# A change to a kernel

A Trainium2 kernel in raw Bass. Each change is traced through the code before it is run; then its result is given, and at the end why.

## The inputs

From the reference program:

~~~python
kernel_name = 'mk_adj_resnorm_d4_adj_r2_aa1e63'
~~~

The reference program's inputs, by name, type and shape:

~~~text
x: float32 [2048, 256]
adj: float32 [2048, 2048]
L0_gnn_W: float32 [8, 256, 32]
L0_gnn_b: float32 [8, 32]
L1_gnn_W: float32 [256, 1024]
L1_gnn_a: float32 [4, 512, 1]
L2_gnn_W1: float32 [512, 256]
L2_gnn_b1: float32 [256]
L2_gnn_W2: float32 [512, 256]
L2_gnn_b2: float32 [256]
L3_gnn_W: float32 [256, 256]
~~~

## The kernel

This version passes the check below. Parts that the changes do not touch are left out, as marked.

~~~python
import math
from contextlib import ExitStack
import concourse.bass as bass
from concourse import mybir
def graph_stack(nc, x_in, xt_in, adj_in, w0_in, b0_in, w1_in, a_in, w2a_in, b1_in, w2b_in, b2_in, w3_in, out):
    F32, F16, BF16 = mybir.dt.float32, mybir.dt.float16, mybir.dt.bfloat16
    ALU, ACT, AX = mybir.AluOpType, mybir.ActivationFunctionType, mybir.AxisListType
    P = 128
    N, D = x_in.shape
    T = N // P
    H, A2 = a_in.shape[0], a_in.shape[1]
    K2 = D // P
    R = 4
    CH = 2 * R * P
    BANKS = CH // P
    SLOTS = 4
    GROUPS = (N // CH) * H
    STEPS = GROUPS * T
    PW = D + 2
    WS = 64.0
    LCAP = 6 * math.log(2.0)
    SLOPE = 0.01
    EPS = 1e-5
    AHEAD = 3
    WARM = 28
    FRONT = 192
    POOL_LOWS = 6
    NL = 16
    LW = N // (NL // 2)
    JH = T // 2
    FIRST_LOADS = (0, 2, 1, 3)
    ctx = ExitStack()
    with ctx:
        def sb(name, shape, dt):
            return ctx.enter_context(nc.sbuf_tensor(name, shape, dt))
        def sem(name):
            return ctx.enter_context(nc.semaphore(name))
        adj = sb("adj", [P, T, N], BF16)
# ... lines 39 to 68 left out
        dis = sb("dis", [P, T], F32)
# ... lines 70 to 72 left out
        was = sb("was", [P, 2, K2, 2, H], F16)
        sd = sb("sd", [P, 2, H, T], F32)
# ... lines 75 to 82 left out
        ps = ctx.enter_context(nc.psum_tensor("ps", [P, 8, 512], F32))
        s_dram = nc.dram_tensor("s_scratch", [H, N], F32, kind="Internal").ap()
        def part(base, words, dt, text, **kw):
            v = base[:, words[0]:words[1]]
            if dt is not F32:
                v = v.bitcast(dt)
            return v.rearrange(text, **kw) if text else v
        LOW = D + 8
        PSET = T * (LOW + D) // 2
        pset = [part(arena, (s * PSET, (s + 1) * PSET), F16, "p (t f) -> p t f", t=T) for s in range(2)]
        own = part(arena, (2 * PSET, 2 * PSET + T * D), F32, "p (t f) -> p t f", t=T)
        hid = part(arena, (2 * PSET + T * D, 2 * PSET + 2 * T * D), F32, "p (t f) -> p t f", t=T)
        STAGES = 4
        SW = JH * LW
        stage = part(arena, (PSET, PSET + STAGES * SW), F32, "p (s w) -> p s w", s=STAGES)
# ... lines 98 to 102 left out
        VW = T * H * PW // 2
# ... lines 104 to 110 left out
        w2af = part(r_flat, (0, 4 * D), F32, "p (s k f) -> p k s f", s=2, k=K2)
        w2bf = part(r_flat, (4 * D, 8 * D), F32, "p (s k f) -> p k s f", s=2, k=K2)
        SROWS = H * T
        srow = r_flat[0:SROWS, 0:P]
        prod = part(a_flat, (2 * CH, 2 * CH + H * D), F32, "p (h f) -> p h f", h=H)
        xg = part(y[:, :, :].rearrange("p a f -> p (a f)"), (0, BANKS * D), F16, "p (s q f) -> p s q f", s=BANKS, q=2)
        sd_bank = ps[:, 7, 0:2 * H * T].rearrange("p (t c) -> p t c", t=T)
        xt = ring_hl[:, :, :, :].rearrange("p a b c -> p (a b c)").rearrange("p (t c) -> p t c", t=T)
        ld_x = [sem(f"ld_x{i}") for i in range(R)]
        ld_xt = [sem(f"ld_xt{i}") for i in range(6)]
        ld_adj = [sem(f"ld_adj{i}") for i in range(STAGES)]
        ld_w0 = [sem(f"ld_w0{i}") for i in range(K2)]
        ld_w3, ld_w1, ld_w2a, ld_w2b, ld_a, ld_b, ld_b12 = (sem(n) for n in (
            "ld_w3", "ld_w1", "ld_w2a", "ld_w2b", "ld_a", "ld_b", "ld_b12"))
        s_cast, s_cast_act = sem("s_cast"), sem("s_cast_act")
        s_id0, s_id, s_one, s_nh = sem("s_id0"), sem("s_id"), sem("s_one"), sem("s_nh")
# ... lines 127 to 129 left out
        s_xb = sem("s_xb")
        s_hi, s_lo = sem("s_hi"), sem("s_lo")
        s_warm = sem("s_warm")
        s_tc = [sem(f"s_tc{i}") for i in range(2)]
        s_accp, s_sump, s_vp = sem("s_accp"), sem("s_sump"), sem("s_vp")
        s_w, s_ph, s_c = sem("s_w"), sem("s_ph"), sem("s_c")
        s_acc, s_sum = sem("s_acc"), sem("s_sum")
        s_deg, s_degp, s_dis, s_disw = sem("s_deg"), sem("s_degp"), sem("s_dis"), sem("s_disw")
        s_u, s_v, s_h = sem("s_u"), sem("s_v"), sem("s_h")
        s_stat, s_aggr, s_ve, s_rstd, s_norm = (sem(n) for n in ("s_stat", "s_aggr", "s_ve", "s_rstd", "s_norm"))
        s_dmx, s_dmb, s_bias, s_shift, s_gam, s_ones = (sem(n) for n in (
            "s_dmx", "s_dmb", "s_bias", "s_shift", "s_gam", "s_ones"))
        s_ht, s_yh, s_yl = sem("s_ht"), sem("s_yh"), sem("s_yl")
        s_srow = sem("s_srow")
        s_idf, s_hs, s_turn, s_sr = sem("s_idf"), sem("s_hs"), sem("s_turn"), sem("s_sr")
        ld_rho = [sem(f"ld_rho{i}") for i in range(2)]
        s_dsel, s_dcol, s_cap, s_rx = sem("s_dsel"), sem("s_dcol"), sem("s_cap"), sem("s_rx")
        s_e, s_a, s_ah = sem("s_e"), sem("s_a"), sem("s_ah")
        s_al = sem("s_al")
        s_mm = sem("s_mm")
        s_z = sem("s_z")
        s_rd, s_ev, s_add = sem("s_rd"), sem("s_ev"), sem("s_add")
        s_out = sem("s_out")
        def tiles(eng, lo, hi, body):
            t = lo
            while t % R and t < hi:
                body(t, t % R)
                t += 1
            if hi - t > R:
                with eng.Fori(t // R, hi // R) as r:
                    for u in range(R):
                        body(r * R + u, u)
            else:
                for u in range(t, hi):
                    body(u, u % R)
        def groups(eng, body, after):
            body(0, 0, 0)
            with eng.Fori(0, H - 1) as c:
                body(c * 2 + 1, c, 1)
                body(c * 2 + 2, c + 1, 0)
            body(GROUPS - 1, H - 1, 1)
            after(GROUPS - 1)
        CHUNKS = [(0, 1), (1, 2), (2, 4), (4, 5), (5, 6)] + [(t, t + 2) for t in range(6, T, 2)]
        XT_LOADS = [(0, 1), (1, 4), (4, 6), (6, 8), (8, 12), (12, 16)]
        def xt_loaded(t):
            return ld_xt[next(n for n, (lo, hi) in enumerate(XT_LOADS) if lo <= t < hi)], 16
        def cast_done(n):
            if n < STAGES:
                return (s_cast_act if n % 2 else s_cast), n // 2 + 1
            return s_cast_act, n + 1 - STAGES // 2
        def cast_of(n):
            src = stage[:, n % STAGES, :].rearrange("p (j w) -> p j w", j=JH)
            return adj[:, (n % 2) * JH:(n % 2 + 1) * JH, (n // 2) * LW:(n // 2 + 1) * LW], src
        PLACES = {3: {5: [0], 6: [1, 2], 7: [3, 4], 8: [5, 6], **{t: [t - 2] for t in range(9, T)}},
                  4: {6: [0], 7: [1], 8: [2, 3], 9: [4], 10: [5], 11: [6, 7], 12: [8], 13: [9], 14: [10, 11], 15: [12]}}
        TAKES = {3: {5: [0], 6: [1, 2], 7: [3, 4], 8: [5, 6], **{t: [t - 2] for t in range(9, T)}},
                 4: {4: [0], 5: [1], 6: [2, 3], 7: [4], 9: [5], 10: [6, 7], 11: [8], 12: [9], 14: [10, 11], 15: [12]}}
        LEFT = {3: T - 2, 4: T - 3}
        TURN_OVER = T - 1
        def turned(k, t):
            return s_tc[t % 2], 16 * ((k - 1) * T // 2 + t // 2 + 1)
        def prep_bank(k, u):
            return ps[:, 4 + u, :]
        at = bass.ds
        w0r = w0_in.rearrange("(k p) h e -> p k (h e)", p=P)
        block = ctx.enter_context(nc.Block())
# ... lines 196 to 203 left out
            def load_adj(n):
                if n >= STAGES:
                    sp.wait_ge(*cast_done(n - STAGES))
                sp.dma_start(stage[:, n % STAGES, :], adj_n[n]).then_inc(ld_adj[n % STAGES], 16)
# ... lines 208 to 210 left out
            def load_x(r):
                sp.dma_start(x[:, r * R:(r + 1) * R, :], xr[:, r * R:(r + 1) * R, :]).then_inc(ld_x[r], 16)
# ... lines 213 to 243 left out
            def load_rho(h, q):
                sp.dma_start(rho[:, q, :], s_dram[at(h, 1), q * CH:(q + 1) * CH].partition_broadcast(P))\
                  .then_inc(ld_rho[q], 16)
# ... lines 247 to 266 left out
            def store(t, u):
                sp.wait_ge(s_norm, t + (3 * T + 1))
                sp.dma_start(out.rearrange("(t p) d -> t p d", p=P)[at(t, 1)].rearrange("a p d -> p (a d)"),
                             x[:, at(t, 1), :].rearrange("p a d -> p (a d)")).then_inc(s_out, 16)
            tiles(sp, 0, T, store)
            sp.wait_ge(s_out, 16 * T)
        LAST_BANKS = [*range(R, BANKS), *range(R)]
        prep_w = {0: w0, 2: w2a, 3: w2b, 4: w3}
        def tile_of(buf, t):
            return buf[:, at(t, 1), :].rearrange("p a f -> p (a f)")
        @block.scalar
        def _(act):
            act.dma_start(w0f[:, 0, :], w0r[:, 0, :]).then_inc(ld_w0[0], 16)
            def w0_hi(kk):
                act.wait_ge(ld_w0[kk], 16)
                nc.scalar.activation(w0[:, 0, kk, :], w0f[:, kk, :], ACT.Copy, scale=WS)\
                  .then_inc(s_wh if kk == K2 - 1 else s_w0h, 1)
            def split_hi(k, t, u, src, ready):
                ready(act)
                if k == 2 and t >= R:
                    act.wait_ge(*turned(2, t - R))
                nc.scalar.activation(xs[:, u, 0, :], tile_of(src, t), ACT.Copy).then_inc(s_hi, 1)
            def take_p(k, t, u):
                act.wait_ge(s_w, t + (k * T + 1))
                b = prep_bank(k, u)
                dst = pset[k % 2][:, at(t, 1), 0:D].rearrange("p a f -> p (a f)")
                src = b[:, D:2 * D] if k in (2, 3) else b[:, 0:D]
                if k == 4:
                    nc.scalar.activation(tile_of(own, t), src, ACT.Copy, scale=dis2w[:, at(t, 1)])
                nc.scalar.activation(dst, src, ACT.Copy, scale=disw[:, at(t, 1)] if k == 4 else 1 / WS)\
                  .then_inc(s_ph, 1)
            def joint(k, src, ready):
                for t in range(AHEAD, T + AHEAD + 1):
                    if t < T:
                        split_hi(k, t, t % R, src, lambda e: ready(e, t))
                    if t - AHEAD > 0:
                        take_p(k, t - AHEAD - 1, (t - AHEAD - 1) % R)
            def w1_hi(kk):
                act.wait_ge(ld_w1, 16)
                ins = nc.scalar.activation(w1[:, 0, kk, :], w1ff[:, kk, :], ACT.Copy, scale=WS)
                if kk == K2 - 1:
                    ins.then_inc(s_wh, 1)
            def turned_hi(lo, hi):
                act.wait_ge(*xt_loaded(lo))
                nc.scalar.activation(xt[:, lo:hi, 0:D], xts[:, lo:hi, :], ACT.Copy).then_inc(s_hi, hi - lo)
# ... lines 312 to 323 left out
            def cast_n(n):
                act.wait_ge(ld_adj[n % STAGES], (n // STAGES + 1) * 16)
                nc.scalar.activation(*cast_of(n), ACT.Copy).then_inc(s_cast_act, 1)
            def w2_hi():
                for buf, src, s in ((w2a, w2af, ld_w2a), (w2b, w2bf, ld_w2b)):
                    act.wait_ge(s, 16)
                    nc.scalar.activation(buf[:, 0, :, :].rearrange("p k (s f) -> p k s f", s=2), src, ACT.Copy,
                                         scale=WS).then_inc(s_wh, 1)
            def w3_hi():
                act.wait_ge(ld_w3, 16)
                nc.scalar.activation(w3[:, 0, :, :], w3f, ACT.Copy, scale=WS).then_inc(s_wh, 1)
            def was_hi():
                act.wait_ge(s_wa, 4 * K2)
                nc.scalar.activation(was[:, 0], wa[:, :, :, :], ACT.Copy, scale=WS).then_inc(s_wah, 1)
            def gat_hi(t):
                act.wait_ge(s_norm, t + 1)
                if t >= BANKS:
                    act.wait_ge(*turned(1, t - BANKS))
                nc.scalar.activation(xg[:, t % BANKS, 0, :], x[:, t, :], ACT.Copy).then_inc(s_hi, 1)
# ... lines 343 to 347 left out
            CAST = cast_n
# ... lines 349 to 354 left out
            def rho_exp(h, q):
                act.wait_ge(ld_rho[q], (h + 1) * 16)
                nc.scalar.activation(rho[:, q, :], rho[:, q, :], ACT.Exp, scale=-(1 - SLOPE),
                                     bias=capv[:, :]).then_inc(s_rx, 1)
            def value_hi(t, u):
                for half in range(2):
                    act.wait_ge(s_ht, t * 2 + (half + 1))
                    nc.scalar.activation(
                        val[0][:, at(t, 1), 2 * half:2 * half + 2, 0:D].rearrange("p a h f -> p (a h) f"),
                        ps[:, 2 * u + half, :].rearrange("p (h f) -> p h f", h=2), ACT.Copy, scale=1 / WS)\
                      .then_inc(s_yh, 1)
            for t in range(R - 1):
                value_hi(t, t)
            act.wait_ge(s_turn, 1)
            act.wait_ge(s_wl, 4)
            nc.scalar.activation(srow, ps[0:SROWS, 7, 0:P], ACT.Copy).then_inc(s_sr, 1)
            tiles(act, R - 1, T - 2 * R, value_hi)
            act.wait_ge(s_wl, 5)
# ... lines 373 to 377 left out
            def exp_adj(p, h, q, jt):
                if not (isinstance(p, int) and p == 0 and jt < SLOTS):
                    act.wait_ge(s_al, p * T + (jt + 1 - SLOTS))
                act.wait_ge(s_shift, H)
                nc.scalar.activation(ring_a[:, jt % SLOTS, :], adj[:, jt, q * CH:(q + 1) * CH], ACT.Exp,
                                     bias=shift[:, at(h, 1), jt]).then_inc(s_e, 1)
            def att_hi(p, jt):
                act.wait_ge(s_a, p * T + (jt + 1))
                if jt > 3:
                    act.wait_ge(s_mm, p * (T - 1) + (jt - 3))
                elif isinstance(p, int) and p == 0:
                    act.wait_ge(s_ht, 2 * R * (jt + 1))
                elif jt == 3:
                    act.wait_ge(s_z, p * BANKS)
                else:
                    act.wait_ge(s_mm, p * (T - 1) + (jt - 2))
                nc.scalar.activation(ring_hl[:, jt % SLOTS, 0], ring_a[:, jt % SLOTS], ACT.Copy).then_inc(s_ah, 1)
# ... lines 395 to 401 left out
            def scale_attention(p):
                for b in range(BANKS):
                    act.wait_ge(s_rd, p * BANKS + (b + 1))
                    nc.scalar.activation(y[:, b, :], ps[:, b, 0:D], ACT.Copy, scale=rden[:, b:b + 1]).then_inc(s_ev, 1)
            def group(p, h, q):
                first = isinstance(p, int) and p == 0
                for jt in range(T):
                    if first and jt < SLOTS:
                        continue
                    if jt == 4 and not first:
                        scale_attention(p - 1)
                    if jt == T - 1 and not first:
                        act.wait_ge(s_add, p * 32)
                    exp_adj(p, h, q, jt)
                    if jt > 0:
                        att_hi(p, jt - 1)
                    elif jt == 0:
                        att_hi(p - 1, T - 1)
                    if jt == 8 and not (isinstance(p, int) and p == GROUPS - 1):
                        rho_exp(h + q, 1 - q)
                    if jt == T - 1 and isinstance(p, int) and p == GROUPS - 1:
                        act.wait_ge(s_al, STEPS - SLOTS + 1)
                        for t in range(AHEAD):
                            split_hi(2, t, t, x, lambda e: e.wait_ge(s_norm, t + (T + 1)))
            groups(act, group, lambda p: att_hi(p, T - 1))
            joint(2, x, lambda e, t: e.wait_ge(s_norm, t + (T + 1)))
            for k in (3, 4):
                tiles(act, 0, T, lambda t, u: take_p(k, t, u))
        @block.tensor
        def _(pe):
            TERMS = [(0, 0), (0, 1), (1, 0)]
            def project(k, t, u):
                if k == 0 and isinstance(t, int) and t == 0:
                    pe.wait_ge(s_w0l, 1)
                if k > 0:
                    pe.wait_ge(*turned(k, t))
                else:
                    pe.wait_ge(s_lo, t + 1)
                if k == 2 and t < R:
                    pe.wait_ge(s_ev, BANKS * (GROUPS - 1) + 1 + t)
                elif k > 1 or (k == 0 and t >= R):
                    pe.wait_ge(s_c, t + (k * T + 1 - R))
                xtt = tile_of(xt, t)
                bank = prep_bank(k, u)
                def xpart(a, kk):
                    return xtt[:, (a * K2 + kk) * P:(a * K2 + kk + 1) * P]
                steps = [(a, b, kk) for kk in range(K2) for a, b in TERMS]
                if k == 1:
                    for n, (a, b, kk) in enumerate(steps):
                        ins = nc.tensor.matmul(sd_bank[:, t, :], xpart(a, kk),
                                               was[:, b, kk, :, :].rearrange("p s h -> p (s h)"),
                                               start=(n == 0), stop=(n == len(steps) - 1))
                    ins.then_inc(s_w, 1)
                    return
                w = prep_w[k]
                width = w.shape[3]
                for n, (a, b, kk) in enumerate(steps):
                    if k == 0 and isinstance(t, int) and t == 0 and n == len(TERMS):
                        pe.wait_ge(s_wl, 1)
                    ins = nc.tensor.matmul(bank[:, 0:width], xpart(a, kk), w[:, b, kk, :],
                                           start=(n == 0), stop=(n == len(steps) - 1))
                ins.then_inc(s_w, 1)
            def agg_step(a, k, it, bank, j, done):
                width = D + 1 if a == 0 else D
                pp = pset[k % 2]
                lhs = adj[:, j, at(it * P, P)]
                nc.tensor.matmul(ps[:, bank, 0:width], lhs, pp[:, j, 0:width], start=(j == 0), stop=False)
                ins = nc.tensor.matmul(ps[:, bank, 0:D], lhs, pp[:, j, LOW:LOW + D], start=False, stop=(j == T - 1))
                if done:
                    ins.then_inc(s_acc, 1)
            def group0(a, k, js):
                if 0 in js and len(js) > 1:
                    order = [(j, it) for it in range(R) for j in js]
                else:
                    order = [(j, it) for j in js for it in range(R)]
                for n, (j, it) in enumerate(order):
                    if n < len(js) or it == 0:
                        pe.wait_ge(s_c, k * T + j + 1)
                    if j == 0 and a > 0:
                        pe.wait_ge(s_sum, (a - 1) * T + T - R + it + 1)
                    agg_step(a, k, it, it, j, j == T - 1)
            def joint(k, a, due, ready=lambda j: None):
                j = 0
                for t in range(T):
                    project(k, t, t % R)
                    while j < due(t):
                        ready(j)
                        group0(a, k, [j])
                        j += 1
                while j < T:
                    ready(j)
                    group0(a, k, [j])
                    j += 1
            def last_tile():
                pe.wait_ge(s_sum, 4 * T - R)
                for b, lo, hi, done in ((R - 1, 0, FRONT, s_accp), (R, FRONT, D, s_acc)):
                    for j in range(T):
                        lhs = adj[:, j, (T - 1) * P:T * P]
                        for half, first in ((0, j == 0), (1, False)):
                            ins = nc.tensor.matmul(ps[:, b, lo:hi], lhs,
                                                   pset[0][:, j, LOW * half + lo:LOW * half + hi],
                                                   start=first, stop=(half == 1 and j == T - 1))
                    ins.then_inc(done, 1)
            def rest(a, knext, ready):
                k = (0, 2, 3, 4)[a]
                def one(t, u):
                    pe.wait_ge(s_sum, t + (a * T - R + 1))
                    for j in range(T):
                        if j % JH == 0:
                            ready(t, u, j // JH)
                        for n in PLACES[knext].get(t, []) if knext in PLACES and j == T - 2 else []:
                            project(knext, n, n % R)
                        agg_step(a, k, t, u, j, j == T - 1)
                one(R, 0)
                if knext in PLACES:
                    for t in range(R + 1, T):
                        one(t, t % R)
                else:
                    tiles(pe, R + 1, T if a < 3 else T - R, one)
                if a == 3:
                    for t in range(T - R, T - 1):
                        one(t, t % R)
                    last_tile()
            def tail(k, a):
                group0(a, k, range(0, 5))
                for n, t in enumerate(range(LEFT[k], T)):
                    project(k, t, t % R)
                    group0(a, k, range(5 + 4 * n, 9 + 4 * n if t < T - 1 else T))
            pe.wait_ge(s_warm, 1)
            for _ in range(WARM):
                nc.tensor.matmul(ps[:, 0, 0:P], warm, warm, start=True, stop=True)
            def columns_cast(j):
                if j == 0:
                    pe.wait_ge(s_one, 1)
                if j % JH == 0:
                    pe.wait_ge(*cast_done(STAGES // 2 + j // JH))
            joint(0, 0, lambda t: 0, columns_cast)
            def cast_ready(t, u, half):
                pe.wait_ge(s_cast_act, t + (half + 1 - u % 2 - STAGES // 2))
            rest(0, None, cast_ready)
            def values_half(t, u, half):
                xtt = tile_of(xt, t)
                if not (isinstance(t, int) and t < R):
                    pe.wait_ge(s_yl, t * 2 + (half + 1 - 2 * R))
                steps = [(a, b, kk) for kk in range(K2) for a, b in TERMS]
                for n, (a, b, kk) in enumerate(steps):
                    ins = nc.tensor.matmul(ps[:, 2 * u + half, :], xtt[:, (a * K2 + kk) * P:(a * K2 + kk + 1) * P],
                                           w1[:, b, kk, half * 512:(half + 1) * 512],
                                           start=(n == 0), stop=(n == len(steps) - 1))
                ins.then_inc(s_ht, 1)
            def values(t, u):
                for half in range(2):
                    values_half(t, u, half)
# ... lines 555 to 557 left out
            for n, share in enumerate(shares):
                for t in share:
                    project(1, t, t % R)
                if n < R:
                    pe.wait_ge(s_sum, T - R + n + 1)
                values_half(n // 2, n // 2, n % 2)
            project(1, T - 1, R - 1)
            values_half(3, 3, 0)
            pe.wait_ge(s_c, 2 * T)
            pe.wait_ge(s_idf, 1)
            nc.tensor.matmul(ps[0:SROWS, 7, 0:P], sd[:, 0, :, :].rearrange("p h t -> p (h t)"), ident_f[:, :],
                             start=True, stop=True).then_inc(s_turn, 1)
            pe.wait_ge(s_sr, 1)
            values_half(3, 3, 1)
            tiles(pe, R, T, values)
            pe.wait_ge(s_ones, 1)
            def group(p, h, q):
                first = isinstance(p, int) and p == 0
                for jt in range(T):
                    pe.wait_ge(s_al, p * T + (jt + 1))
                    for b in range(BANKS):
                        if isinstance(p, int) and p == GROUPS - 1 and jt == T - 1:
                            b = LAST_BANKS[b]
                        if jt == 0 and first:
                            pe.wait_ge(s_yl, 2 * T - 2 * R + b + 1)
                        if jt == 0 and not first:
                            pe.wait_ge(s_ev, p * BANKS + (b + 1 - BANKS))
                        hi = ring_hl[:, jt % SLOTS, 0, b * P:(b + 1) * P]
                        lo = ring_hl[:, jt % SLOTS, 1, b * P:(b + 1) * P]
                        v_hi, v_lo = (val[s][:, jt, at(h, 1), 0:D + 1 - s].rearrange("p a f -> p (a f)")
                                      for s in range(2))
                        acc = ps[:, b, 0:D + 1]
                        nc.tensor.matmul(acc, hi, v_hi, start=(jt == 0), stop=False)
                        nc.tensor.matmul(ps[:, b, 0:D], hi, v_lo, start=False, stop=False)
                        ins = nc.tensor.matmul(acc, lo, v_hi, start=False, stop=(jt == T - 1))
                        if jt == T - 1:
                            ins.then_inc(s_z, 1)
                    if jt < T - 1:
                        ins.then_inc(s_mm, 1)
            group(0, 0, 0)
            with pe.Fori(0, H - 1) as c:
                with pe.Fori(0, 2) as i:
                    group(c * 2 + i + 1, c + i, None)
            group(GROUPS - 1, H - 1, 1)
            pe.wait_ge(s_wl, 5)
            def attention_read(j):
                if j == 0:
                    pe.wait_ge(s_ev, BANKS * GROUPS)
            joint(2, 1, lambda t: t - 1, attention_read)
            rest(1, 3, lambda *_: None)
            tail(3, 2)
            rest(2, 4, lambda *_: None)
            tail(4, 3)
            rest(3, None, lambda *_: None)
        @block.vector
        def _(dve):
            def cast_n(n):
                dve.wait_ge(ld_adj[n % STAGES], (n // STAGES + 1) * 16)
                nc.vector.tensor_copy(*cast_of(n)).then_inc(s_cast, 1)
            def split_lo(k, t, u, src):
                dve.wait_ge(s_hi, t + (k * T + 1))
                nc.vector.tensor_sub(xs[:, u, 1, :], tile_of(src, t), xs[:, u, 0, :]).then_inc(s_lo, 1)
            def take(k, t, u):
                b = prep_bank(k, u)
                dve.wait_ge(s_ph, t + ((k - (k > 1)) * T + 1))
                hi = pset[k % 2][:, at(t, 1), 0:D].rearrange("p a f -> p (a f)")
                lo = pset[k % 2][:, at(t, 1), LOW:LOW + D].rearrange("p a f -> p (a f)")
                ot = tile_of(own, t)
                if k in (2, 3):
                    nc.vector.scalar_tensor_tensor(ot, b[:, 0:D], 1 / WS, b12[:, k - 2, :],
                                                   op0=ALU.mult, op1=ALU.add)
                src = b[:, D:2 * D] if k in (2, 3) else b[:, 0:D]
                nc.vector.scalar_tensor_tensor(lo, src, disw[:, at(t, 1)] if k == 4 else 1 / WS, hi,
                                               op0=ALU.mult, op1=ALU.subtract).then_inc(s_c, 1)
            def hold(s, value):
                dve.wait_ge(s, value)
                nc.vector.memset(held[:, :], 0.0)
            def statistics(l, slot):
                nc.vector.bn_stats(stat[:, slot, :], x[:, l - T, :]).then_inc(s_stat, 1)
                hold(s_stat, l + 1)
                nc.vector.bn_aggr(mv[:, slot, :], stat[:, slot, :]).then_inc(s_aggr, 1)
            def normalise(l, slot, xt_, src):
                dve.wait_ge(s_rstd, l + 1)
                nc.vector.tensor_scalar(xt_, src, mv[:, slot, 0:1], rstd[:, slot:slot + 1],
                                        ALU.subtract, ALU.mult).then_inc(s_norm, 1)
            def stages(a, k, t, u):
                q, l = t + a * T, t + (a - 2) * T
                acc, xt_, ot, ht_, tot = ps[:, u, 0:D], tile_of(x, t), tile_of(own, t), tile_of(hid, t), total[:, u, :]
                def first():
                    if a == 0:
                        dve.wait_ge(s_xb, t + 1)
                    dve.wait_ge(s_acc, q + 1)
                    if a == 0:
                        nc.vector.tensor_copy(deg[:, at(t, 1)], ps[:, u, D:D + 1]).then_inc(s_deg, 1)
                        nc.vector.tensor_tensor(tot, acc, xt_, ALU.add).then_inc(s_sum, 1)
                    elif a == 3:
                        nc.vector.scalar_tensor_tensor(ot, acc, dis[:, at(t, 1)], ot, op0=ALU.mult, op1=ALU.add)\
                          .then_inc(s_sum, 1)
                    else:
                        nc.vector.tensor_tensor(ht_ if a == 1 else ot, acc, ot, ALU.add).then_inc(s_sum, 1)
                def relu():
                    dve.wait_ge(s_sum, q + 1)
                    if a == 1:
                        nc.vector.tensor_scalar(ht_, ht_, 0.0, None, ALU.max).then_inc(s_h, 1)
                    elif a == 2:
                        nc.vector.scalar_tensor_tensor(ot, ot, 0.0, ht_, op0=ALU.max, op1=ALU.add).then_inc(s_u, 1)
                def residual():
                    if a == 2:
                        dve.wait_ge(s_u, t + 1)
                    else:
                        dve.wait_ge(s_sum, q + 1)
                    nc.vector.scalar_tensor_tensor(tot, ot, 0.0, xt_, op0=ALU.max, op1=ALU.add).then_inc(s_v, 1)
                def stats():
                    if a == 0:
                        dve.wait_ge(s_sum, q + 1)
                    else:
                        dve.wait_ge(s_v, l + 1)
                    nc.vector.bn_stats(stat[:, u, :], tot).then_inc(s_stat, 1)
                def aggregate_stats():
                    hold(s_stat, q + 1)
                    nc.vector.bn_aggr(mv[:, u, :], stat[:, u, :]).then_inc(s_aggr, 1)
                out_ = [first]
                if a in (1, 2):
                    out_.append(relu)
                if a > 1:
                    out_.append(residual)
                if a != 1:
                    out_ += [stats, aggregate_stats]
                late_ = [lambda: normalise(q, u, xt_, tot)] if a != 1 else []
                def split():
                    if t < R:
                        dve.wait_ge(*turned(k - 1, t + T - R))
                    else:
                        dve.wait_ge(*turned(k, t - R))
                    if a == 1:
                        dve.wait_ge(s_h, t + 1)
                        nc.vector.tensor_scalar(xs[:, u, 0, :], ht_, 0.0, None, ALU.max).then_inc(s_hi, 1)
                    else:
                        nc.vector.tensor_scalar(xs[:, u, 0, :], tot, mv[:, u, 0:1], rstd[:, u:u + 1],
                                                ALU.subtract, ALU.mult).then_inc(s_hi, 1)
                if k in (3, 4):
                    late_.append(split)
                return out_, late_
# ... lines 701 to 734 left out
                def one(t, u):
                    early, late_ = stages(a, k, t, u)[0], stages(a, k, t - 1, (u - 1) % R)[1]
                    if isinstance(t, int) and t == R:
                        late_ = []
                    if isinstance(t, int) and t in fill:
                        late_ += fill[t]
                    for n in range(max(len(early), len(late_))):
                        for st in early[n:n + 1] + late_[n:n + 1]:
                            st()
# ... lines 744 to 771 left out
            def sum_products(n):
                dve.wait_ge(s_prod, n + 1)
                heads = slice(2 * (n % 2), 2 * (n % 2) + 2)
                nc.vector.reduce_sum(wa[:, n // 4, n // 2 % 2, heads], prod[:, heads], axis=AX.X).then_inc(s_wa, 1)
            def turned_lo(lo, hi):
                dve.wait_ge(s_hi, hi)
                nc.vector.tensor_sub(xt[:, lo:hi, D:2 * D], xts[:, lo:hi, :], xt[:, lo:hi, 0:D]).then_inc(s_lo, hi - lo)
# ... lines 779 to 790 left out
            def weight_lo(n, buf, src, halves=range(K2)):
                dve.wait_ge(s_wh, n + 1)
                for kk in halves:
                    hi, lo = buf[:, 0, kk, :], buf[:, 1, kk, :]
                    if n in (2, 3):
                        hi, lo = (v.rearrange("p (s f) -> p s f", s=2) for v in (hi, lo))
                    ins = nc.vector.scalar_tensor_tensor(lo, src[:, kk], WS, hi, op0=ALU.mult, op1=ALU.subtract)
                if kk == K2 - 1:
                    ins.then_inc(s_wl, 1)
            def was_lo():
                dve.wait_ge(s_wah, 1)
                nc.vector.scalar_tensor_tensor(was[:, 1], wa[:, :, :, :], WS, was[:, 0],
                                               op0=ALU.mult, op1=ALU.subtract).then_inc(s_was, 1)
            fill = {t: [lambda t=t: sum_products(t - R)] for t in range(R, R + 4 * K2)}
            fill[8].append(lambda: weight_lo(1, w1, w1ff, [0]))
# ... lines 806 to 817 left out
            def value_lo(t, u):
                for half in range(2):
                    dve.wait_ge(s_yh, t * 2 + (half + 1))
                    hi, lo = (val[s][:, at(t, 1), 2 * half:2 * half + 2, 0:D].rearrange("p a h f -> p (a h) f")
                              for s in range(2))
                    nc.vector.scalar_tensor_tensor(lo, ps[:, 2 * u + half, :].rearrange("p (h f) -> p h f", h=2),
                                                   1 / WS, hi, op0=ALU.mult, op1=ALU.subtract).then_inc(s_yl, 1)
            value_lo(0, 0)
            nc.vector.memset(val[0][:, :, :, D], float(H)).then_inc(s_ones, 1)
            value_lo(1, 1)
            dve.wait_ge(s_w, 2 * T)
            nc.vector.tensor_scalar(sd[:, :, :, :].rearrange("p s h t -> p t (s h)"), sd_bank, 1 / WS, None,
                                    ALU.mult).then_inc(s_c, T)
            dve.wait_ge(s_c, 2 * T)
            nc.vector.reduce_max(dmx[:, :], dall[:, :, :].rearrange("p t h -> p h t"), axis=AX.X).then_inc(s_dmx, 1)
            value_lo(2, 2)
            dve.wait_ge(s_dmb, 1)
            nc.vector.tensor_scalar(bias_b[:, :], dmb[:, :], -SLOPE, None, ALU.mult).then_inc(s_bias, 1)
            nc.vector.tensor_scalar(bias_g[:, :], dmb[:, :], -(1 - SLOPE), LCAP, ALU.mult, ALU.add).then_inc(s_bias, 1)
            dve.wait_ge(s_bias, 2)
            for h in range(H):
# ... lines 839 to 846 left out
            dve.wait_ge(s_sr, 1)
            nc.vector.tensor_scalar(srow, srow, dcol[0:SROWS, :], 0.0, ALU.add, ALU.max).then_inc(s_cap, 1)
            value_lo(R - 1, R - 1)
            tiles(dve, R, T - 2 * R, value_lo)
            dve.wait_ge(s_gam, H)
            def weights(p, h, q, jt):
                if jt == 0:
                    dve.wait_ge(s_rx, p + 1)
                dve.wait_ge(s_e, p * T + (jt + 1))
                a = ring_a[:, jt % SLOTS, :]
                nc.vector.scalar_tensor_tensor(a, rho[:, q, :], gam[:, at(h, 1), jt], a, op0=ALU.max, op1=ALU.mult)\
                  .then_inc(s_a, 1)
            def att_lo(p, jt):
                dve.wait_ge(s_ah, p * T + (jt + 1))
                nc.vector.tensor_sub(ring_hl[:, jt % SLOTS, 1], ring_a[:, jt % SLOTS], ring_hl[:, jt % SLOTS, 0])\
                  .then_inc(s_al, 1)
# ... lines 863 to 869 left out
            def invert_sums(p, banks):
                for b in banks:
                    dve.wait_ge(s_z, p * BANKS + (b + 1))
                    nc.vector.reciprocal(rden[:, b:b + 1], ps[:, b, D:D + 1]).then_inc(s_rd, 1)
            def take_attention(p, q, banks=range(BANKS)):
                for n in range(BANKS + 1):
# ... lines 876 to 886 left out
            def chunk_statistics(q, it):
                if it == 0:
                    dve.wait_ge(s_add, 32 * (GROUPS - 1))
                if it == BANKS:
                    dve.wait_ge(s_ev, BANKS * GROUPS)
                statistics(T + it, it % R)
            def chunk_normalise(it):
                normalise(T + it, it % R, x[:, it, :], x[:, it, :])
            def group(p, h, q):
                first, last = (isinstance(p, int) and p == n for n in (0, GROUPS - 1))
                for jt in range(T):
                    if not (first and jt < SLOTS):
                        weights(p, h, q, jt)
                        if jt == 3 and not first:
                            invert_sums(p - 1, range(R))
                        if jt > 0:
                            att_lo(p, jt - 1)
                        else:
                            att_lo(p - 1, T - 1)
                        if jt == 3 and not first:
                            invert_sums(p - 1, range(R, BANKS))
                    if last and 7 <= jt < 6 + BANKS:
                        chunk_statistics(0, jt - 7)
                    if last and 8 <= jt < 6 + BANKS:
                        chunk_normalise(jt - 8)
            def end(p):
                att_lo(p, T - 1)
                chunk_normalise(BANKS - 2)
                chunk_statistics(0, BANKS - 1)
                take_attention(p, 1, LAST_BANKS)
# ... lines 917 to 932 left out
            first_sums(3, None)
            other_sums(3, None)
        @block.gpsimd
        def _(pool):
            nc.gpsimd.memset(warm, 0.0).then_inc(s_warm, 1)
            nc.gpsimd.memset(ident[:, :], 0.0).then_inc(s_id0, 1)
            nc.gpsimd.memset(pset[0][:, :, D:D + 1], 1.0).then_inc(s_one, 1)
            pool.wait_ge(s_id0, 1)
            nc.gpsimd.affine_select(out=ident[:, :], in_=ident[:, :], compare_op=ALU.not_equal, fill=1.0, base=0,
                                    pattern=[[-1, P]], channel_multiplier=1).then_inc(s_id, 1)
            nc.gpsimd.memset(neghalf[:, :], -0.5).then_inc(s_nh, 1)
            nc.gpsimd.memset(epsv[:, :], EPS).then_inc(s_nh, 1)
            nc.gpsimd.memset(capv[:, :], LCAP).then_inc(s_nh, 1)
            pool.wait_ge(s_id, 1)
            nc.gpsimd.tensor_copy(ident_f[:, :], ident[:, :]).then_inc(s_idf, 1)
            nc.gpsimd.memset(head_of[:, :], 1.0).then_inc(s_hs, 1)
            pool.wait_ge(s_hs, 1)
            nc.gpsimd.affine_select(out=head_of[:, :], in_=head_of[:, :], compare_op=ALU.is_ge, fill=0.0, base=0,
# ... lines 951 to 956 left out
            for lo, hi in CHUNKS[5:]:
                pool.wait_ge(s_hi, hi)
                nc.gpsimd.tensor_sub(xt[:, lo:hi, D:2 * D], xts[:, lo:hi, :], xt[:, lo:hi, 0:D]).then_inc(s_lo, hi - lo)
            pool.wait_ge(ld_b, 16)
            def add_b0(t):
                pool.wait_ge(ld_x[t // R], 16)
                nc.gpsimd.tensor_tensor(x[:, t, :], x[:, t, :], bias0, ALU.add).then_inc(s_xb, 1)
            for t in range(2 * R):
                add_b0(t)
            def product(n):
                if n == 0:
                    pool.wait_ge(ld_w1, 16)
                    pool.wait_ge(ld_a, 16)
                heads = slice(2 * (n % 2), 2 * (n % 2) + 2)
                if n >= 2:
                    pool.wait_ge(s_wa, n - 1)
                nc.gpsimd.tensor_tensor(prod[:, heads], w1f[:, n // 4, heads], abc[:, heads, n // 2 % 2, :], ALU.mult)\
                  .then_inc(s_prod, 1)
            def inv_std(l, slot):
                pool.wait_ge(s_aggr, l + 1)
                nc.gpsimd.tensor_tensor(veps[:, slot:slot + 1], mv[:, slot, 1:2], epsv[:, :], ALU.add).then_inc(s_ve, 1)
                pool.wait_ge(s_ve, l + 1)
                nc.gpsimd.tensor_tensor(rstd[:, slot:slot + 1], veps[:, slot:slot + 1], neghalf[:, 0:1], ALU.pow)\
                  .then_inc(s_rstd, 1)
            def prep_lo(k, t, u, src):
                pool.wait_ge(s_hi, t + (k * T + 1))
                to = xg[:, t % BANKS] if k == 1 else xs[:, u]
                nc.gpsimd.tensor_sub(to[:, 1, :], tile_of(src, t), to[:, 0, :]).then_inc(s_lo, 1)
# ... lines 985 to 1017 left out
            def norm_and_last_lo(t, u):
                inv_std(t + 2 * T, u)
                prep_lo(4, t, u, x)
            tiles(pool, 0, T, norm_and_last_lo)
            tiles(pool, 3 * T, 4 * T, inv_std)
_ORDER = ["x", "adj", "L0_gnn_W", "L0_gnn_b", "L1_gnn_W", "L1_gnn_a", "L2_gnn_W1", "L2_gnn_b1", "L2_gnn_W2",
          "L2_gnn_b2", "L3_gnn_W"]
def kernel(**inputs):
# ... lines 1026 to 1040 left out
    for k in (_ORDER[0], "x_turned", *_ORDER[1:]):
        a = np.ascontiguousarray(host[k])
        arrays[f"in_{k}"] = a
        args.append(nc.dram_tensor(f"in_{k}", a.shape, _mybir.dt.from_np(a.dtype), kind="ExternalInput").ap())
    args.append(nc.dram_tensor("out_x", host["x"].shape, _mybir.dt.float32, kind="ExternalOutput").ap())
# ... lines 1046 to 1049 left out
~~~

## The check

Each version is built for the chip and then run in the instruction-level simulator with its race detector on. The run must end, and the outputs must be finite and agree with the reference within bounds. A version can fail by a data race, a semaphore race, a deadlock, NaN or inf, wrong values, a read of memory that it has not written, or a refusal by the build. The simulator fills memory that was never written with NaN and refuses most reads of bytes that still belong to an earlier tile.

## Change 1, to the kernel above

~~~diff
--- before.py
+++ after.py
@@ -87,8 +87,8 @@
             if dt is not F32:
                 v = v.bitcast(dt)
             return v.rearrange(text, **kw) if text else v
-        LOW = D + 8
-        PSET = T * (LOW + D) // 2
+        LOW, ROW = D, 2 * D + 8
+        PSET = T * ROW // 2
         pset = [part(arena, (s * PSET, (s + 1) * PSET), F16, "p (t f) -> p t f", t=T) for s in range(2)]
         own = part(arena, (2 * PSET, 2 * PSET + T * D), F32, "p (t f) -> p t f", t=T)
         hid = part(arena, (2 * PSET + T * D, 2 * PSET + 2 * T * D), F32, "p (t f) -> p t f", t=T)
@@ -114,7 +114,7 @@
         srow = r_flat[0:SROWS, 0:P]
         prod = part(a_flat, (2 * CH, 2 * CH + H * D), F32, "p (h f) -> p h f", h=H)
         xg = part(y[:, :, :].rearrange("p a f -> p (a f)"), (0, BANKS * D), F16, "p (s q f) -> p s q f", s=BANKS, q=2)
-        sd_bank = ps[:, 7, 0:2 * H * T].rearrange("p (t c) -> p t c", t=T)
+        sd_bank = ps[:, 7, 0:2 * 2 * H * T].rearrange("p (t b c) -> p t b c", t=T, b=2)
         xt = ring_hl[:, :, :, :].rearrange("p a b c -> p (a b c)").rearrange("p (t c) -> p t c", t=T)
         ld_x = [sem(f"ld_x{i}") for i in range(R)]
         ld_xt = [sem(f"ld_xt{i}") for i in range(6)]
@@ -133,14 +133,14 @@
         s_tc = [sem(f"s_tc{i}") for i in range(2)]
         s_accp, s_sump, s_vp = sem("s_accp"), sem("s_sump"), sem("s_vp")
         s_w, s_ph, s_c = sem("s_w"), sem("s_ph"), sem("s_c")
-        s_acc, s_sum = sem("s_acc"), sem("s_sum")
+        s_acc, s_sum, s_half = sem("s_acc"), sem("s_sum"), sem("s_half")
         s_deg, s_degp, s_dis, s_disw = sem("s_deg"), sem("s_degp"), sem("s_dis"), sem("s_disw")
         s_u, s_v, s_h = sem("s_u"), sem("s_v"), sem("s_h")
         s_stat, s_aggr, s_ve, s_rstd, s_norm = (sem(n) for n in ("s_stat", "s_aggr", "s_ve", "s_rstd", "s_norm"))
         s_dmx, s_dmb, s_bias, s_shift, s_gam, s_ones = (sem(n) for n in (
             "s_dmx", "s_dmb", "s_bias", "s_shift", "s_gam", "s_ones"))
         s_ht, s_yh, s_yl = sem("s_ht"), sem("s_yh"), sem("s_yl")
-        s_srow = sem("s_srow")
+        s_srow, s_sdl = sem("s_srow"), sem("s_sdl")
         s_idf, s_hs, s_turn, s_sr = sem("s_idf"), sem("s_hs"), sem("s_turn"), sem("s_sr")
         ld_rho = [sem(f"ld_rho{i}") for i in range(2)]
         s_dsel, s_dcol, s_cap, s_rx = sem("s_dsel"), sem("s_dcol"), sem("s_cap"), sem("s_rx")
@@ -186,6 +186,7 @@
                  4: {4: [0], 5: [1], 6: [2, 3], 7: [4], 9: [5], 10: [6, 7], 11: [8], 12: [9], 14: [10, 11], 15: [12]}}
         LEFT = {3: T - 2, 4: T - 3}
         TURN_OVER = T - 1
+        WHOLE = (1, 3)
         def turned(k, t):
             return s_tc[t % 2], 16 * ((k - 1) * T // 2 + t // 2 + 1)
         def prep_bank(k, u):
@@ -358,7 +359,8 @@
                                      bias=capv[:, :]).then_inc(s_rx, 1)
             def value_hi(t, u):
                 for half in range(2):
-                    act.wait_ge(s_ht, t * 2 + (half + 1))
+                    held_back = isinstance(t, int) and t == R - 1 and half == 1
+                    act.wait_ge(s_ht, t * 2 + (half + (4 if held_back else 1)))
                     nc.scalar.activation(
                         val[0][:, at(t, 1), 2 * half:2 * half + 2, 0:D].rearrange("p a h f -> p (a h) f"),
                         ps[:, 2 * u + half, :].rearrange("p (h f) -> p h f", h=2), ACT.Copy, scale=1 / WS)\
@@ -447,10 +449,11 @@
                     return xtt[:, (a * K2 + kk) * P:(a * K2 + kk + 1) * P]
                 steps = [(a, b, kk) for kk in range(K2) for a, b in TERMS]
                 if k == 1:
-                    for n, (a, b, kk) in enumerate(steps):
-                        ins = nc.tensor.matmul(sd_bank[:, t, :], xpart(a, kk),
-                                               was[:, b, kk, :, :].rearrange("p s h -> p (s h)"),
-                                               start=(n == 0), stop=(n == len(steps) - 1))
+                    for a, kk in ((0, 0), (1, 0), (0, 1), (1, 1)):
+                        parts = 2 - a
+                        ins = nc.tensor.matmul(sd_bank[:, t, 0:parts, :], xpart(a, kk),
+                                               was[:, 0:parts, kk, :, :].rearrange("p b s h -> p b (s h)"),
+                                               start=(a + kk == 0), stop=(a + kk == 2))
                     ins.then_inc(s_w, 1)
                     return
                 w = prep_w[k]
@@ -465,12 +468,15 @@
                 width = D + 1 if a == 0 else D
                 pp = pset[k % 2]
                 lhs = adj[:, j, at(it * P, P)]
-                nc.tensor.matmul(ps[:, bank, 0:width], lhs, pp[:, j, 0:width], start=(j == 0), stop=False)
-                ins = nc.tensor.matmul(ps[:, bank, 0:D], lhs, pp[:, j, LOW:LOW + D], start=False, stop=(j == T - 1))
+                if a in WHOLE:
+                    ins = nc.tensor.matmul(ps[:, bank, :], lhs, pp[:, j, 0:2 * D], start=(j == 0), stop=(j == T - 1))
+                else:
+                    nc.tensor.matmul(ps[:, bank, 0:width], lhs, pp[:, j, LOW:LOW + width], start=(j == 0), stop=False)
+                    ins = nc.tensor.matmul(ps[:, bank, 0:D], lhs, pp[:, j, 0:D], start=False, stop=(j == T - 1))
                 if done:
                     ins.then_inc(s_acc, 1)
             def group0(a, k, js):
-                if 0 in js and len(js) > 1:
+                if len(js) > 1 and (0 in js or (a in WHOLE and T - 1 in js)):
                     order = [(j, it) for it in range(R) for j in js]
                 else:
                     order = [(j, it) for j in js for it in range(R)]
@@ -490,8 +496,9 @@
                         j += 1
                 while j < T:
                     ready(j)
-                    group0(a, k, [j])
-                    j += 1
+                    js = range(T - 2, T) if a in WHOLE and j == T - 2 else [j]
+                    group0(a, k, js)
+                    j += len(js)
             def last_tile():
                 pe.wait_ge(s_sum, 4 * T - R)
                 for b, lo, hi, done in ((R - 1, 0, FRONT, s_accp), (R, FRONT, D, s_acc)):
@@ -524,9 +531,11 @@
                     last_tile()
             def tail(k, a):
                 group0(a, k, range(0, 5))
+                each = (T - 2 - 5) // (T - LEFT[k])
                 for n, t in enumerate(range(LEFT[k], T)):
                     project(k, t, t % R)
-                    group0(a, k, range(5 + 4 * n, 9 + 4 * n if t < T - 1 else T))
+                    group0(a, k, range(5 + each * n, 5 + each * (n + 1) if t < T - 1 else T - 2))
+                group0(a, k, range(T - 2, T))
             pe.wait_ge(s_warm, 1)
             for _ in range(WARM):
                 nc.tensor.matmul(ps[:, 0, 0:P], warm, warm, start=True, stop=True)
@@ -561,15 +570,19 @@
                 if n < R:
                     pe.wait_ge(s_sum, T - R + n + 1)
                 values_half(n // 2, n // 2, n % 2)
+            values_half(3, 3, 0)
+            values_half(R, 0, 0)
             project(1, T - 1, R - 1)
-            values_half(3, 3, 0)
+            values_half(R, 0, 1)
             pe.wait_ge(s_c, 2 * T)
             pe.wait_ge(s_idf, 1)
             nc.tensor.matmul(ps[0:SROWS, 7, 0:P], sd[:, 0, :, :].rearrange("p h t -> p (h t)"), ident_f[:, :],
                              start=True, stop=True).then_inc(s_turn, 1)
+            values_half(R + 1, 1, 0)
             pe.wait_ge(s_sr, 1)
             values_half(3, 3, 1)
-            tiles(pe, R, T, values)
+            values_half(R + 1, 1, 1)
+            tiles(pe, R + 2, T, values)
             pe.wait_ge(s_ones, 1)
             def group(p, h, q):
                 first = isinstance(p, int) and p == 0
@@ -603,7 +616,7 @@
             def attention_read(j):
                 if j == 0:
                     pe.wait_ge(s_ev, BANKS * GROUPS)
-            joint(2, 1, lambda t: t - 1, attention_read)
+            joint(2, 1, lambda t: t - 3, attention_read)
             rest(1, 3, lambda *_: None)
             tail(3, 2)
             rest(2, 4, lambda *_: None)
@@ -642,6 +655,7 @@
                                         ALU.subtract, ALU.mult).then_inc(s_norm, 1)
             def stages(a, k, t, u):
                 q, l = t + a * T, t + (a - 2) * T
+                low = ps[:, u, D:2 * D]
                 acc, xt_, ot, ht_, tot = ps[:, u, 0:D], tile_of(x, t), tile_of(own, t), tile_of(hid, t), total[:, u, :]
                 def first():
                     if a == 0:
@@ -651,10 +665,17 @@
                         nc.vector.tensor_copy(deg[:, at(t, 1)], ps[:, u, D:D + 1]).then_inc(s_deg, 1)
                         nc.vector.tensor_tensor(tot, acc, xt_, ALU.add).then_inc(s_sum, 1)
                     elif a == 3:
+                        nc.vector.scalar_tensor_tensor(ot, low, dis[:, at(t, 1)], ot, op0=ALU.mult, op1=ALU.add)\
+                          .then_inc(s_half, 1)
+                        dve.wait_ge(s_half, t + (T + 1))
                         nc.vector.scalar_tensor_tensor(ot, acc, dis[:, at(t, 1)], ot, op0=ALU.mult, op1=ALU.add)\
                           .then_inc(s_sum, 1)
+                    elif a == 1:
+                        nc.vector.tensor_tensor(ht_, low, ot, ALU.add).then_inc(s_half, 1)
+                        dve.wait_ge(s_half, t + 1)
+                        nc.vector.tensor_tensor(ht_, acc, ht_, ALU.add).then_inc(s_sum, 1)
                     else:
-                        nc.vector.tensor_tensor(ht_ if a == 1 else ot, acc, ot, ALU.add).then_inc(s_sum, 1)
+                        nc.vector.tensor_tensor(ot, acc, ot, ALU.add).then_inc(s_sum, 1)
                 def relu():
                     dve.wait_ge(s_sum, q + 1)
                     if a == 1:
@@ -826,8 +847,11 @@
             nc.vector.memset(val[0][:, :, :, D], float(H)).then_inc(s_ones, 1)
             value_lo(1, 1)
             dve.wait_ge(s_w, 2 * T)
-            nc.vector.tensor_scalar(sd[:, :, :, :].rearrange("p s h t -> p t (s h)"), sd_bank, 1 / WS, None,
-                                    ALU.mult).then_inc(s_c, T)
+            sd_cols = sd[:, :, :, :].rearrange("p s h t -> p t (s h)")
+            nc.vector.tensor_scalar(sd_cols, sd_bank[:, :, 1, :], 1 / WS, None, ALU.mult).then_inc(s_sdl, 1)
+            dve.wait_ge(s_sdl, 1)
+            nc.vector.scalar_tensor_tensor(sd_cols, sd_bank[:, :, 0, :], 1 / WS, sd_cols,
+                                           op0=ALU.mult, op1=ALU.add).then_inc(s_c, T)
             dve.wait_ge(s_c, 2 * T)
             nc.vector.reduce_max(dmx[:, :], dall[:, :, :].rearrange("p t h -> p h t"), axis=AX.X).then_inc(s_dmx, 1)
             value_lo(2, 2)
@@ -936,7 +960,7 @@
         def _(pool):
             nc.gpsimd.memset(warm, 0.0).then_inc(s_warm, 1)
             nc.gpsimd.memset(ident[:, :], 0.0).then_inc(s_id0, 1)
-            nc.gpsimd.memset(pset[0][:, :, D:D + 1], 1.0).then_inc(s_one, 1)
+            nc.gpsimd.memset(pset[0][:, :, 2 * D:2 * D + 1], 1.0).then_inc(s_one, 1)
             pool.wait_ge(s_id0, 1)
             nc.gpsimd.affine_select(out=ident[:, :], in_=ident[:, :], compare_op=ALU.not_equal, fill=1.0, base=0,
                                     pattern=[[-1, P]], channel_multiplier=1).then_inc(s_id, 1)
~~~

### Trace

**Step 1. Hunks in order.**
1. `LOW, ROW = D, 2 * D + 8`, `PSET = T * ROW // 2`: row layout of `pset`.
2. `sd_bank` becomes `[P, T, 2, 2H]` in bank 7.
3. New semaphores `s_half`, `s_sdl`.
4. New `WHOLE = (1, 3)`.
5. `value_hi`: a larger `s_ht` value for tile 3, half 1.
6. `project(1, ...)`: four matmuls in place of six.
7. `agg_step`: one 512-wide matmul for a in `WHOLE`, otherwise low part first.
8. `group0`, `joint`, `tail`: order of (j, it) and share sizes.
9. PE values: tiles 4 and 5 are pulled forward and interleaved.
10. `joint(2, 1, ...)`: due `t - 3`.
11. `first()`: two-step sums for a = 1 and 3.
12. `sd` is formed in two vector instructions.
13. Pool memset of ones moves to column 2D.

**Step 2. Constants.** `value_hi` puts two heads in a 512-column bank, so D = 256. `K2 = 2`. `XT_LOADS` ends at 16, so T = 16 and N = 2048. The `val` halves give H = 4.

**Step 3. Layout.** Old PSET = 16·(264+256)/2 = 4160; new = 16·520/2 = 4160. `own`, `hid` and `stage` do not move. A row is 520 elements: high 0:256, low 256:512, pad 512:520. `take` writes `LOW:LOW + D` = 256:512, `take_p` writes 0:256. The ones sit at 512, which neither touches. For a = 0 the first matmul reads `pp[:, j, LOW:LOW + width]` = 256:513, so output column 256 is the ones column, read as `deg`. PE still waits `s_one` in `columns_cast(0)`. The second matmul adds the high part over 0:256 with start False, and its bits were set by the first. `last_tile` uses `LOW * half + lo`, giving 0 or 256 plus lo, which matches the new row.

**Step 4. 512-wide matmul.** `ps[:, bank, :]` is 512 fp32, exactly one 2 KiB bank; the Trainium skill's PSUM page allows one matmul output up to one bank. Banks used are u = 0..3, while `prep_bank` is 4..7, so wider outputs meet no projection. Start at j = 0 covers all 512 columns, so both halves are fresh. Can the next start hit a bank whose low half is still being read? `rest` and `group0` wait `s_sum`, whose increment now comes from the second vector instruction, issued after `dve.wait_ge(s_half, ...)` on the first. Both reads are finished by then.

**Step 5. `s_half` values.** a = 1 raises it once per tile: t = 0 gives 1, t = 15 gives 16, waits t + 1. a = 3 continues with waits t + 17: t = 0 waits 17, t = 14 waits 31. Only DVE increments. Does tile 15 of a = 3 come through `first()`? Its columns 192:256 are in bank 4, and `acc` is `ps[:, u, 0:D]` of bank 3, so that closure could not have served it before the change either; its handling lies in left-out lines. The in-place `ht_` and `ot` rewrites each read after `s_half`. Each instruction has one PSUM input and one SBUF input, as the PSUM page requires.

**Step 6. `project(1, t)`.** `sd_bank` spans 2·2·4·16 = 256 columns. (0,0): parts 2, start, writes high·high to b = 0 and high·low to b = 1. (1,0): parts 1, adds low·high to b = 0. (0,1) adds both, (1,1) adds b = 0 and stops. The products are the same three as `TERMS`. `was[:, 0:parts, kk]` merges (s h), which are adjacent, giving [P, parts, 8] on both sides. Start clears the bank-7 bits of earlier tiles, but their groups are complete and data stays. Do b = 1 cells suffer from lacking stop? The PSUM page states that `last_mm` has no observable effect on hardware. The low half of `was` is now in the first matmul; the old second matmul needed it without any wait between, so the wait stands ahead of this loop, in lines left out.

**Step 7. `sd`.** DVE waits `s_w` 32, so every tile is written. The first instruction writes b = 1 scaled, raises `s_sdl`; after the wait the second adds b = 0 scaled and raises `s_c` by 16. Shapes are [P, 16, 8] throughout. PE's transpose into bank 7 waits `s_c` 32, after both reads.

**Step 8. PE values order.** The shares loop yields `s_ht` 1..6 (tiles 0..2, since tile 3 half 0 always followed it). New sequence:
- (3,0) is 7, bank 6.
- (4,0) is 8, bank 0, waits `s_yl` 1.
- project(1,15).
- (4,1) is 9, bank 1, waits `s_yl` 2.
- turn matmul.
- (5,0) is 10, bank 2, waits `s_yl` 3.
- `s_sr`; (3,1) is 11, bank 7.
- (5,1) is 12, bank 3, waits `s_yl` 4.
- `tiles(pe, 6, ...)`: 6, 7 unrolled, then Fori(2, 4).

ACT: tile 3 half 0 waits 7, correct. Half 1 is `3*2 + (1+4)` = 11, correct. Tile 4 waits 9 and 10 (actual 8, 9); tile 5 waits 11 and 12 (actual 10, 12). Tile 6 waits 13, the normal count. `tiles(act, 3, 8)` passes plain ints, so `held_back` is recognised.

**Step 9. Can this order block?** `s_yl` 1..4 come from `value_lo(0, 0)` and `value_lo(1, 1)`, both ahead of DVE's `wait_ge(s_w, 2 * T)`. They need `value_hi` 0 and 1, ahead of ACT's `s_turn`, with `s_ht` at most 4. So project(1,15) is not waited on by what PE awaits; its own inputs come from normalising and `gat_hi`, whose call sites are left out. ACT then meets `s_turn`, raises `s_sr`, and PE continues. No cycle shows.

**Step 10. Other readers of `s_ht`.** `att_hi(0, 0)` waits 8 before overwriting ring slot 0, which aliases `xt` tiles 0..3. Count 8 no longer includes (3,1), the 11th, which reads tile 3. That looks like a race. But ACT has earlier run `tiles(act, R - 1, T - 2 * R, value_hi)`, whose tile 7 half 1 waits 16. ACT is in order, so (3,1) is complete before any `att_hi`; `att_lo` follows through `s_ah`. For slot 1 the value 16 covers tiles 4..7, since counts 1..16 are tiles 0..7. This closes.

**Step 11. Bank reuse.** `s_yl` 1 implies `s_yh` 1, so ACT and DVE have both left bank 0. Bank 6's last take ended before aggregation 0 finished (`s_c` 16 waited). Bank 7 is rewritten after `s_sr`.

**Step 12. Aggregation order.** `joint(2, 1)`: due reaches 12 at t = 15, then j = 12, 13 singly, then range(14, 16) it-major. Waits run at n = 0, 1 for j = 14, 15 (`s_c` 47, 48). `attention_read(0)` still precedes j = 0. `joint(0, 0)` stays single, since 0 is not in `WHOLE`. `tail(3)`: each = 4: 0–4, 5–8, 9–13, 14–15. `tail(4)`: each = 3: 0–4, 5–7, 8–10, 11–13, 14–15. Every j is visited once; `s_acc` rises in it order.

**Step 13. Weighing.** No fault is met in the printed lines. The riskiest access is the `ring_hl` overwrite against the delayed read of `xt` tile 3, closed by ACT's earlier wait of `s_ht` 16 in `value_hi`; next is half 1 of tile 3, closed by value 11. What remains is the left-out vector code. The forecast is that the version passes.

Verdict before the run: it passes the check (chance of passing: 88 in 100).

### Result

The version passed the check.

## Why change 1 passed

A near version failed with a data race:

~~~text
RaceCondition: Single-core race (core 0)
READ(adj) without proper synchronization with prior op WRITE(adj) which is DVE instruction #21, but this READ is only synchronized with DVE instructions through #20.
Prior Instruction I-6163 : DVE TensorCopy wait:S[ld_adj2]>=16 out=[dt.bfloat16@adj_set+256:[[32768, 128], [2048, 8], [1, 256]]] in=[dt.float32@arena_set+8256:[[16512, 128], [1, 2048]]]  update:S[s_cast]++1
[cut]
~~~

From that version to this one:

~~~diff
--- before.py
+++ after.py
@@ -496,4 +496,5 @@
                         j += 1
                 while j < T:
+                    ready(j)
                     js = range(T - 2, T) if a in WHOLE and j == T - 2 else [j]
                     group0(a, k, js)
~~~

One place that is easy to break is the rewritten loop `while j < T:` in `joint`, where steps of j may now be grouped. `joint(0, 0, lambda t: 0, columns_cast)` has due 0, so the part of aggregation 0 for tiles 0 to 3 runs wholly there (`rest` does the other tiles, with `cast_ready`), and `ready(j)` is its only direct wait for the adjacency casts. `columns_cast` waits `cast_done(2)` at j = 0 and `cast_done(3)` at j = 8: `s_cast` 2 and `s_cast_act` 2. Because each casting engine works in order, casts 0 to 3 are then done, which are columns 0:512, the ones tiles 0 to 3 read.

The near version lacks just that `ready(j)`. Its message names cast 2: it waits `ld_adj2` for 16, reads `arena_set+8256` (4160 + 2·2048) and writes 256 columns from 256 for 8 j, raising `s_cast`. The reader is cut; likely it is `lhs = adj[:, j, at(it * P, P)]` in `agg_step` with it = 2 or 3. Its other waits, `s_c` among them, reach DVE only through #20, while the cast is #21. The rule, from the message and the code: a read must be ordered, by some wait, behind its own writer on another engine.

Grouping j = 14 and 15 calls only `ready(14)`. That loses nothing: `columns_cast` acts only at multiples of 8 and a = 0 is not in `WHOLE`, while `attention_read` acts at j = 0.

On a chip. No chip run of this version is shown, and a pass in the simulator leaves that open.

The trace in hindsight. The forecast was right. Steps 8 and 10 did the main work: `s_ht` 11 for tile 3 half 1, and ACT's wait of 16 before any `att_hi`; both recount. Step 12 recounts too (due 12 at t = 15, `s_c` 47 and 48), but checks `ready` only for `attention_read`. Step 3 cites `columns_cast` only for `s_one`. The cast wait, which the near version shows to be decisive, was left unexamined.

Step 8's six shares, step 6's wait for `was`, step 5's tile 15 and step 9's normalising rest on left-out lines or inference. The pass settles for the checker that these produced no race, deadlock or wrong value.

To carry over. When a change regroups a loop that calls a readiness hook before each step, check for every caller that the hook still runs before the first read at each index where it really waits, and which writers that wait covers.
